# A change to a kernel

A Trainium2 kernel in Tile. Each change is traced through the code before it is run; then its result is given, and at the end why.

## The inputs

The reference program's inputs, by name, type and shape:

~~~text
L0_attn_x: float32 [2, 2048, 256]
L0_attn_Wq: float32 [256, 256]
L0_attn_Wk: float32 [256, 256]
L0_attn_Wv: float32 [256, 512]
L0_attn_Wg: float32 [256, 512]
L0_attn_Wgk1: float32 [256, 16]
L0_attn_Wgk2: float32 [16, 256]
L0_attn_bgk2: float32 [256]
L0_attn_Wo: float32 [512, 256]
L0_attn_g_norm_weight: float32 [128]
L0_ffn_Wr: float32 [256, 8]
L0_ffn_W1: float32 [8, 256, 384]
L0_ffn_W2: float32 [8, 384, 256]
L0_ffn_W3: float32 [8, 256, 384]
L1_attn_ln_gamma: float32 [256]
L1_attn_ln_beta: float32 [256]
L1_attn_W_in: float32 [256, 1024]
L1_attn_conv_w: float32 [512, 1, 4]
L1_attn_conv_b: float32 [512]
L1_attn_A_log: float32 [16]
L1_attn_B_mat: float32 [16, 512]
L1_attn_C_mat: float32 [512, 16]
L1_attn_D_vec: float32 [512]
L1_attn_Wd: float32 [512, 512]
L1_attn_bd: float32 [512]
L1_attn_W_out: float32 [512, 256]
L1_ffn_Wq: float32 [2048, 256]
L1_ffn_keys: float32 [8, 128, 2, 128]
L1_ffn_W_in: float32 [512, 256]
L1_ffn_W_out: float32 [256, 512]
L1_ffn_in_a: float32 [4096, 256]
L1_ffn_in_b: float32 [4096, 512]
L1_ffn_out_a: float32 [4096, 512]
L1_ffn_out_b: float32 [4096, 256]
L2_attn_W_ret: float32 [256, 256]
L2_attn_b_ret: float32 [256]
L2_attn_ln1_scale: float32 [256]
L2_attn_ln1_bias: float32 [256]
L2_attn_W1: float32 [256, 1024]
L2_attn_b1: float32 [1024]
L2_attn_W2: float32 [1024, 256]
L2_attn_b2: float32 [256]
L2_attn_ln2_scale: float32 [256]
L2_attn_ln2_bias: float32 [256]
L2_ffn_k0: bool [512, 1024]
L2_ffn_k1: bool [1024, 1024]
L2_ffn_k2: bool [1024, 256]
L2_ffn_s0: float32 []
L2_ffn_s1: float32 []
L2_ffn_s2: float32 []
L3_attn_q_proj_weight: float32 [256, 256]
L3_attn_k_proj_weight: float32 [256, 256]
L3_attn_v_proj_weight: float32 [256, 256]
L3_attn_o_proj_weight: float32 [256, 256]
L3_ffn_theta: float32 [256, 256]
L3_ffn_phi: float32 [256, 256]
L3_ffn_theta_noise: float32 [256, 256]
L3_ffn_phi_noise: float32 [256, 256]
~~~

## The kernel

This version passes the check below. Parts that the changes do not touch are left out, as marked.

~~~python
from contextlib import ExitStack
import concourse.bass as bass
import concourse.tile as tile
from concourse import mybir
from concourse._compat import with_exitstack
F32 = mybir.dt.float32
U32 = mybir.dt.uint32
U8 = mybir.dt.uint8
BF16 = mybir.dt.bfloat16
F32R = mybir.dt.float32r
AF = mybir.ActivationFunctionType
ALU = mybir.AluOpType
AX = mybir.AxisListType
P = 128
B, S, D = 2, 2048, 256
T = B * S
NT = T // P
EPS = 1e-5
LEVELS = (64, 32, 16, 8, 4, 2, 1)
NEG = -1e30
TINY = 2.0 ** -116
SLOT = 2048
TB0 = 256
MB = 256
NG = 10
# ... lines 26 to 39 left out
NROW = _at
CST = {"ident": 0, "maskq": 128, "tri": 256, "sel": 384, "one16": 512, "iota8": 513, "iotab": 521,
       "iotap": 560, "low16": 561}
NCST = 562
class Ctx:
    pass
def mm(nc, out, pairs):
    n = len(pairs)
    for i, (lhsT, rhs) in enumerate(pairs):
        nc.tensor.matmul(out, lhsT, rhs, start=(i == 0), stop=(i == n - 1))
def norm(g, pool, src, dst, nt):
    nc = g.nc
    st = pool.tile([P, nt, 6], F32, name="ln_st", tag="ln_st")
    mv = pool.tile([P, nt, 2], F32, name="ln_mv", tag="ln_mv")
    for i in range(nt):
        nc.vector.bn_stats(st[:, i, :], src[:, i, :])
        nc.vector.bn_aggr(mv[:, i, :], st[:, i, :])
    rs = pool.tile([P, nt], F32, name="ln_rs", tag="ln_rs")
    nc.scalar.activation(rs, mv[:, :, 1], AF.Sqrt, bias=g.eps)
    nc.vector.reciprocal(rs, rs)
    for i in range(nt):
        nc.vector.tensor_scalar(dst[:, i, :], src[:, i, :], mv[:, i, 0:1], rs[:, i : i + 1],
                                ALU.subtract, ALU.mult)
def turn(g, src, dst, nt, scale=None, bias=None):
    nc = g.nc
    for c in range(2):
        ps = g.psum()
# ... lines 67 to 80 left out
    live = [[n, st, 0.0] for n, st in streams]
# ... lines 82 to 109 left out
def moe(g, tc, a, es, rt, r, xgd, yd):
    with tc.tile_pool(name="route2", bufs=1, side="right") as wk:
        yield from route(g, tc, a, rt, wk, r, xgd)
    mo = es.enter_context(tc.tile_pool(name="moe", bufs=2, side="right", reuse_waits="tile"))
# ... lines 114 to 123 left out
def route(g, tc, a, rt, wk, r, xgd):
# ... lines 125 to 128 left out
    cst = g.cst
    wr = wk.tile([P, 2, 8], F32, name="wr")
# ... lines 131 to 133 left out
    rows = xgd.rearrange("(p q r) d -> p q (r d)", p=P, r=6)
    for q in range(NBLK * MB // P // 6):
        nc.sync.dma_start(rows[:, q, :], zero)
    mv = wk.tile([P, NT, 2], F32, name="mv0")
    rs = wk.tile([P, NT], F32, name="rs0")
    def xnorm(t):
        xn = wk.tile([P, D], F32, name="xn0", tag="xn0", bufs=20)
# ... lines 141 to 144 left out
    for n in (0, 4, 1, 5, 2, 6, 3, 7):
        t4 = slice(4 * n, 4 * n + 4)
        st = wk.tile([P, 4, 6], F32, name="st0", tag="st0", bufs=2)
# ... lines 148 to 152 left out
        xns = [xnorm(4 * n + i) for i in range(4)]
# ... lines 154 to 158 left out
        ps = g.psum2()
# ... lines 160 to 181 left out
    ps = g.psum2()
# ... lines 183 to 209 left out
    for t in [16 * b + n for n in range(NT // 2) for b in range(2)]:
        xn = xnorm(t)
# ... lines 212 to 223 left out
    be = wk.tile([P, NBLK], F32, name="be")
# ... lines 225 to 227 left out
def expert_block(g, a, mo, r, n, xgd, yd):
    nc = g.nc
    W = mo.tile([P, 2304], F32, name="we", tag="we")
    nc.gpsimd.indirect_dma_start(W, None, a["l0_w"], bass.IndirectOffsetOnAxis(ap=r.wi[:, n : n + 1], axis=0))
    w13 = W[:, 0:1536].rearrange("p (k n) -> p k n", k=2)
    w2 = W[:, 1536:2304].rearrange("p (k n) -> p k n", k=3)
    xg = mo.tile([P, 2, D], F32, name="xg", tag="xg")
    rows = slice(n * MB, (n + 1) * MB)
    nc.sync.dma_start(xg, xgd[rows, :].rearrange("(i p) d -> p i d", p=P))
    xt = mo.tile([P, 2, MB], F32, name="xgT", tag="xgT")
    ps = g.psum2()
# ... lines 239 to 244 left out
    for c in range(3):
        ps = g.psum2()
# ... lines 247 to 249 left out
        th = mo.tile([P, MB], F32, name="th", tag="th")
        nc.scalar.activation(th, h, AF.Tanh, scale=0.5)
# ... lines 252 to 254 left out
    ps = g.psum2()
# ... lines 256 to 261 left out
class Attn0:
    def __init__(self, g, es, tc, a):
        nc = g.nc
        self.g, self.nch = g, TB0 // P
        wp = self.wp = es.enter_context(tc.tile_pool(name="gla1", bufs=1))
        self.wk = es.enter_context(tc.tile_pool(name="gla2", bufs=2))
# ... lines 268 to 292 left out
    def block(self, b, blk):
        g, nch, wk, wA, wg, wo, lm, TB = self.g, self.nch, self.wk, self.wA, self.wg, self.wo, self.lm, TB0
        nc = g.nc
        side = nc.vector if blk < 2 else nc.gpsimd
# ... lines 297 to 327 left out
        ps = g.psum()
# ... lines 329 to 337 left out
        nc.scalar.activation(la, la, AF.Exp, scale=-1.0)
# ... lines 339 to 341 left out
        nc.scalar.activation(la, la, AF.Ln, bias=g.one)
# ... lines 343 to 345 left out
        G = wk.tile([P, 2 * TB], F32, name="G", tag="G")
# ... lines 347 to 355 left out
        nc.scalar.activation(kh, kh, AF.Exp, scale=1.0 / 16)
        side.tensor_tensor(kh, kh, kT, ALU.mult)
        yield
        ps = g.psum()
# ... lines 360 to 448 left out
        rr = wk.tile([P, 4 * nch], F32, name="rr", tag="rr")
        for n in range(4 * nch):
            sq = wk.tile([P, P], F32, name="sq", tag="sq")
            nc.scalar.activation(sq, o3[:, n, :], AF.Square, accum_out=rr[:, n : n + 1])
        nc.scalar.activation(rr, rr, AF.Sqrt, bias=g.eps4, scale=4.0 / P)
# ... lines 454 to 457 left out
        py = g.psum()
# ... lines 459 to 465 left out
        xs = g.x[:, ti : ti + nch, :].rearrange("p i d -> p (i d)")
        nc.vector.tensor_tensor(xs, xs, py, ALU.add)
        yield
def layer1(g, tc, a, r):
    nc = g.nc
    TB = 256
    NB = T // TB
    with ExitStack() as es:
        L = Ctx()
        L.TB, L.nt, L.r = TB, TB // P, r
        wp = es.enter_context(tc.tile_pool(name="l1a", bufs=1, reuse_waits="tile"))
        g.w = es.enter_context(tc.tile_pool(name="w1", bufs=4, reuse_waits="tile"))
        psc = es.enter_context(tc.tile_pool(name="psc", bufs=2, space=bass.MemoryType.PSUM, reuse_waits="tile"))
        psk = es.enter_context(tc.tile_pool(name="psk", bufs=3, space=bass.MemoryType.PSUM, reuse_waits="tile"))
        psh = es.enter_context(tc.tile_pool(name="psh", bufs=3, space=bass.MemoryType.PSUM, reuse_waits="tile"))
        L.psc = lambda: psc.tile([P, 512], F32, name="ps_c", tag="m")
        L.psk = lambda: psk.tile([P, 512], F32, name="ps_k", tag="m")
        L.psh = lambda: psh.tile([P, 512], F32, name="ps_h", tag="m")
        L.bt = wp.tile([P, 4, 16], F32, name="bt")
        nc.sync.dma_start(L.bt, a["l1_bt"])
        L.ct = wp.tile([16, 512], F32, name="ct")
        nc.sync.dma_start(L.ct, a["l1_ct"])
        L.na = wp.tile([16, 1], F32, name="na")
# ... lines 489 to 491 left out
        L.inv = wp.tile([P, 2, 32], F32, name="inv")
        nc.vector.memset(L.inv[:, 0, :], 1.0 / 512)
        nc.vector.memset(L.inv[:, 1, :], -1.0 / 512)
        L.four = wp.tile([P, 16], F32, name="four")
# ... lines 496 to 498 left out
        L.wi = wload(g, "l1_wi", 2048, a["l1_wi"]).rearrange("p (k n) -> p k n", k=2)
        wk2 = wp.tile([P, 2, 2048], F32, name="wk2")
        with tc.tile_pool(name="l1q", bufs=1, reuse_waits="tile") as wq:
# ... lines 502 to 513 left out
        L.wk2 = wk2
        L.wd = wload(g, "l1_wd", 2048, a["l1_wd"]).rearrange("p (k n) -> p k n", k=4)
        wc = wload(g, "l1_wc", 2048, a["l1_wc"])
        L.wout = wc[:, 0:1024].rearrange("p (k n) -> p k n", k=4)
        L.fwi = wc[:, 1024:2048].rearrange("p (k n) -> p k n", k=2)
        L.fwo = wload(g, "l1_fwo", 1024, a["l1_fwo"])[:, :1024].rearrange("p (k n) -> p k n", k=4)
        L.wk = es.enter_context(tc.tile_pool(name="l1b", bufs=1, reuse_waits="tile"))
# ... lines 521 to 532 left out
def scan_block(g, L, k, prev):
    nc, wk, TB, nt, pp = g.nc, L.wk, L.TB, L.nt, g.pp
# ... lines 535 to 539 left out
    xb = g.x[:, ti : ti + nt, :]
    k.xn = xn = wk.tile([P, nt, D], F32, name="xn1", tag="xn1", bufs=3)
# ... lines 542 to 557 left out
        ps = L.psc()
# ... lines 559 to 568 left out
    xs = wk.tile([P, 4, TB], F32, name="xs", tag="xs")
    for m in range(4):
        nc.scalar.activation(xs[:, m, :], xr[:, m, 0:TB], AF.Identity, bias=pcol("conv_b", m),
                             scale=pcol("conv_w", 4 * m))
# ... lines 573 to 582 left out
        ps = L.psc()
# ... lines 584 to 590 left out
    nc.scalar.activation(la, la, AF.Exp, scale=-1.0)
# ... lines 592 to 594 left out
    nc.scalar.activation(lc, la, AF.Ln, bias=g.one)
# ... lines 596 to 616 left out
        ps = L.psc()
# ... lines 618 to 620 left out
            nc.vector.scalar_tensor_tensor(xs[:, m, :], xs[:, m, :], pcol("D", m),
                                           ps[:, i * TB : (i + 1) * TB], ALU.mult, ALU.add)
# ... lines 623 to 625 left out
    ps = L.psc()
# ... lines 627 to 631 left out
def norm2(g, pool, src, dst, nt):
    nc = g.nc
    st = pool.tile([P, nt, 6], F32, name="ln_st", tag="ln_st")
    mv = pool.tile([P, nt, 2], F32, name="ln_mv", tag="ln_mv")
# ... lines 636 to 638 left out
    rs = pool.tile([P, nt], F32, name="ln_rs", tag="ln_rs")
    nc.scalar.activation(rs, mv[:, :, 1], AF.Sqrt, bias=g.eps)
    nc.vector.reciprocal(rs, rs)
    mr = pool.tile([P, nt], F32, name="ln_mr", tag="ln_mr")
    nc.vector.scalar_tensor_tensor(mr, mv[:, :, 0], -1.0, rs, ALU.mult, ALU.mult)
    for i in range(nt):
        nc.scalar.activation(dst[:, i, :], src[:, i, :], AF.Identity, bias=mr[:, i : i + 1],
                             scale=rs[:, i : i + 1])
def turn2(g, psum, src, dst, nt, scale=None, bias=None):
    nc = g.nc
    for c in range(2):
        ps = psum()
        for i in range(nt):
            nc.tensor.transpose(ps[:, i * P : (i + 1) * P], src[:, i, c * P : (c + 1) * P], g.ident)
        if scale is not None:
            nc.scalar.activation(dst[:, c, :], ps[:, : nt * P], AF.Identity, bias=bias[:, c : c + 1],
                                 scale=scale[:, c : c + 1])
# ... lines 656 to 658 left out
    nc, wk, TB, nt = g.nc, L.wk, L.TB, L.nt
# ... lines 660 to 681 left out
def rows_block(g, a, L, k):
    nc, wk, nt = g.nc, L.wk, L.nt
    ti = k.tok // P
    for j in range(nt):
        tt = slice(j * P, (j + 1) * P)
        xj = g.x[:, ti + j, :]
        def fetch(tab, h, j=j):
            G = wk.tile([P, 768], F32, name="G1", tag="G1", bufs=NG)
# ... lines 690 to 696 left out
        for h in range(8):
            G = fetch("tab_in", h)
# ... lines 699 to 705 left out
        ps = L.psh()
# ... lines 707 to 715 left out
        for h in range(8):
            G = fetch("tab_out", h)
            nc.vector.tensor_tensor_reduce(scr, hs, G[:, 0:512], k.gate[:, h, j : j + 1], 0.0,
                                           ALU.mult, ALU.add, lout[:, h : h + 1])
            dg = wk.tile([P, P], F32, name="dg", tag="dg", bufs=3)
            nc.scalar.activation(dg, g.ident, AF.Copy, scale=lout[:, h : h + 1])
            nc.tensor.matmul(po[:, 0:D], dg, G[:, 512:768], start=False, stop=(h == 7))
            if h % 2:
                yield
        nc.vector.tensor_tensor(xj, xj, po[:, 0:D], ALU.add)
def layer2(g, tc, a):
    nc = g.nc
    TB = 512
    NB = T // TB
# ... lines 730 to 735 stand in the diff
        po = es.enter_context(tc.tile_pool(name="po", bufs=2, space=bass.MemoryType.PSUM, reuse_waits="tile"))
# ... lines 737 to 754 stand in the diff
        sg = wp.tile([P, 3], F32, name="sg")
        neg = wp.tile([P, 3], F32, name="sg_n")
        nc.vector.tensor_scalar(neg, sv, 0.0, None, ALU.is_lt)
        nc.vector.tensor_scalar(sg, sv, 0.0, None, ALU.is_gt)
        nc.vector.tensor_tensor(sg, sg, neg, ALU.subtract)
        L.so = wp.tile([P, 3], F32, name="so")
        nc.vector.tensor_tensor(L.so, sv, sg, ALU.mult)
        nc.vector.tensor_tensor(L.so[:, 0:1], L.so[:, 0:1], L.so[:, 1:2], ALU.mult)
        nc.vector.scalar_tensor_tensor(L.so[:, 0:1], L.so[:, 0:1], 4.0, sv[:, 2:3], ALU.mult, ALU.mult)
        sg2 = wp.tile([P, 3], F32, name="sg2")
        nc.vector.tensor_scalar(sg2, sg, 2.0, None, ALU.mult)
        b0 = wp.tile([P, 2048], F32R, name="l2_b0")
        bs = [wp.tile([P, 2048], F32R, name=f"l2_b{q + 1}") for q in range(5)]
        with tc.tile_pool(name="l2k", bufs=2, reuse_waits="tile") as pk:
# ... lines 769 to 771 left out
            nc.vector.tensor_tensor(kd, kb[:, 0, :], kb[:, 1, :], ALU.subtract)
            nc.vector.tensor_scalar(b0, kd, sg2[:, 0:1], None, ALU.mult)
            for q in range(5):
                kc = pk.tile([P, 2, 2048], U8, name="kb", tag="kb")
                nc.sync.dma_start(kc[:, 0, :], a["l2_k12"][q])
                if q < 4:
                    nc.vector.tensor_scalar(bs[q], kc[:, 0, :], sg2[:, 1:2], sg[:, 1:2], ALU.mult, ALU.subtract)
                else:
                    nc.vector.tensor_scalar(bs[q], kc[:, 0, :], 2.0, -1.0, ALU.mult, ALU.add)
        L.wk = es.enter_context(tc.tile_pool(name="l2", bufs=1, reuse_waits="tile"))
        L.b0 = b0.rearrange("p (k n) -> p k n", k=2)
        L.b1 = [bs[c // 2][:, (c % 2) * 1024 : (c % 2 + 1) * 1024] for c in range(8)]
        L.b2 = bs[4].rearrange("p (k n) -> p k n", k=8)
        blocks = [Ctx() for _ in range(NB)]
        for n, k in enumerate(blocks):
            k.tok = n * TB
        for n in range(NB + 1):
            net = binary_block(g, L, blocks[n - 1]) if n else iter(())
            if n < NB:
                for many in retention_block(g, L, blocks[n], blocks[n - 1] if n % (NB // B) else None):
                    for _ in range(many):
                        next(net, None)
# ... lines 794 to 800 stand in the diff
        return g.pp[:, PP[name] + i : PP[name] + i + 1]
    ti = k.tok // P
    xb = g.x[:, ti : ti + nt, :]
    xn = wk.tile([P, nt, D], F32, name="xn2", tag="xn2")
    norm(g, wk, xb, xn, nt)
    yield 3
    k.xt = xt = wk.tile([P, 2, TB], F32, name="xt2", tag="xt2", bufs=2)
    turn2(g, L.pa, xn, xt, nt)
# ... lines 809 to 811 left out
    for c in range(2):
        ps = L.pa()
        mm(nc, ps, [(L.wr[:, i, c * P : (c + 1) * P], xt[:, i, :]) for i in range(2)])
        sig = wk.tile([P, TB], F32, name="sig", tag="sig", bufs=2)
        nc.scalar.activation(sig, ps, AF.Sigmoid, bias=pcol("b_ret", c))
        nc.vector.tensor_tensor_scan(ret[:, c, :], sig, L.half,
# ... lines 818 to 821 left out
    for i2 in range(2):
        ps = L.pa()
        for i in range(2):
            for c in range(2):
                ii = 2 * i2 + i
                nc.tensor.transpose(ps[:, i * D + c * P : i * D + (c + 1) * P],
                                    ret[:, c, ii * P : (ii + 1) * P], g.ident)
        xv = xn[:, 2 * i2 : 2 * i2 + 2, :].rearrange("p i d -> p (i d)")
        nc.vector.tensor_tensor(xv, xv, ps, ALU.add)
    h = wk.tile([P, nt, D], F32, name="h2", tag="h2")
    norm(g, wk, xn, h, nt)
    nc.gpsimd.tensor_tensor(h, h, row("ln1s"), ALU.mult)
    nc.gpsimd.tensor_tensor(h, h, row("ln1b"), ALU.add)
# ... lines 835 to 841 stand in the diff
    yield 1
    f = wk.tile([P, 8, TB], F32, name="f2", tag="f2")
    for m in range(8):
        ps = L.pa()
        mm(nc, ps, [(L.w1[:, i, m * P : (m + 1) * P], hT[:, i, :]) for i in range(2)])
        nc.scalar.activation(f[:, m, :], ps, AF.Gelu_apprx_tanh, bias=pcol("b1", m))
        if m % 2:
            yield 1
    nc.gpsimd.tensor_tensor(h, h, row("b2"), ALU.add)
    for i2 in range(2):
        ps = L.pa()
        for i in range(2):
            ii = 2 * i2 + i
            mm(nc, ps[:, i * D : (i + 1) * D],
               [(f[:, m, ii * P : (ii + 1) * P], L.w2[:, m, :]) for m in range(8)])
# ... lines 857 to 859 left out
    norm(g, wk, h, xn, nt)
# ... lines 861 to 864 left out
def binary_block(g, L, k):
    nc, wk, TB, nt = g.nc, L.wk, L.TB, L.nt
# ... lines 867 to 873 left out
        for part in (1, 0):
# ... lines 875 to 879 left out
        ps = L.pf()
# ... lines 881 to 885 left out
    for m in range(8):
        ps = L.pf()
        mm(nc, ps, [(wc[:, m * P : (m + 1) * P], part[:, c, :]) for part in h0[::-1] for c, wc in enumerate(L.b1)])
        h1.append(wk.tile([P, 2, TB], F32R, name="hb1", tag="hb1", bufs=3))
# ... lines 890 to 895 left out
    for i2 in range(2):
        t0 = k.tok // P + 2 * i2
        xv = g.x[:, t0 : t0 + 2, :].rearrange("p i d -> p (i d)")
        nc.vector.scalar_tensor_tensor(xv, po[i2], L.so[:, 0:1], xv, ALU.mult, ALU.add)
    yield
def polar_weights(g, a, th, an, n, cs):
    nc = g.nc
    nc.gpsimd.tensor_tensor(an[:, 0, :], th[:, 0, :], th[:, 1, :], ALU.add)
    nc.gpsimd.tensor_tensor(an[:, 1, :], th[:, 2, :], th[:, 3, :], ALU.add)
    nc.gpsimd.tensor_scalar(n[:, 0, :], an[:, 0, :], 0.15915494309189535, 0.25, ALU.mult, ALU.add)
    nc.gpsimd.tensor_scalar(n[:, 1, :], an[:, 1, :], 0.15915494309189535, None, ALU.mult)
    nc.gpsimd.tensor_scalar(n, n, 12582912.0, None, ALU.add)
    nc.gpsimd.tensor_scalar(n, n, 12582912.0, None, ALU.subtract)
    for c in (6.28125, 0.0019350051879882812, 3.019916050561733e-07):
        nc.gpsimd.tensor_scalar(th[:, 0:2, :], n, -c, None, ALU.mult)
# ... lines 911 to 966 stand in the diff
            return slice(32 * j, 32 * j + 32)
        class Group:
            pass
        pieces, steps = [], []
        now = 0
        def later(when, f, on_pe):
            (pieces if on_pe else steps).append((now + when, f))
        def group(n8):
            G = Group()
# ... lines 976 to 981 stand in the diff
        def qk(G):
            def piece(n):
                def go():
# ... lines 985 to 991 stand in the diff
                    for j in range(4):
                        nc.sync.dma_start(G.kT[32 * j : 32 * j + 16, c], both[32 * j + 16 : 32 * j + 32, :])
                    G.made = n + 1
                return go
            return [piece(n) for n in range(8)]
        def values(b):
# ... lines 998 to 1005 stand in the diff
            return [tile_of(t) for t in range(NQ)]
        def fold(G, n):
            mn = mns[n % 2]
            def one():
                nc.vector.tensor_reduce(mn.rearrange("p t (j e) -> p t j e", e=32)[:, :, :, 16],
                                        G.mp[:, 4 * n : 4 * n + 4], AX.X, ALU.min)
            def two():
                ps = f_tile()
                for i in range(4):
                    nc.tensor.transpose(ps[:, i * P : (i + 1) * P], mn[:, i, :], g.ident)
                qv = G.qT[:, n * 512 : (n + 1) * 512]
                nc.vector.tensor_tensor(qv, qv, ps, ALU.add)
                assert G.folded == n
                G.folded = n + 1
            later(0, one, False)
            later(3, two, True)
        def divide(G, qb, av, end):
            odd = G.n % 2
            if odd:
                sv = wb.tile([P, 512], F32, name="sv", tag="sv")
            else:
                sv = wb.tile([P, 512], F32, name=f"se{qb}", tag=f"se{qb}", bufs=1)
                ses[qb] = sv
            nc.scalar.copy(sv, av)
            rr = rrs[qb % 2]
            rt = wb.tile([P, 16], F32, name="rt", tag="rt")
            def deal(back):
                for j in range(4):
                    few, all_ = (rr if back else sv)[32 * j + 16 : 32 * j + 17, :], rt[row(j), :]
# ... lines 1035 to 1038 left out
            def over():
                ps = f_tile()
                mm(nc, ps, [(sel, rr)])
                nc.vector.tensor_tensor(sv, sv, ps, ALU.mult)
                if odd:
                    join()
            def over_at_once():
                ps = f_tile()
                mm(nc, ps, [(sel, sv)])
                for i in range(4):
                    c = slice(i * P, (i + 1) * P)
                    nc.vector.reciprocal(rr[:, c], ps[:, c])
                    nc.vector.tensor_tensor(sv[:, c], sv[:, c], rr[:, c], ALU.mult)
                join()
            def join():
                for j in range(4):
                    q = (nc.sync, nc.scalar)[j % 2] if end else nc.sync
                    q.dma_start(ses[qb][32 * j + 16 : 32 * j + 32, :], sv[32 * j : 32 * j + 16, :])
            t0 = G.b * NQ + 4 * qb
            def prod(i2):
                def go():
                    se = ses[qb]
                    ps = f_tile()
                    for i in range(2):
                        ii = 2 * i2 + i
                        mm(nc, ps[:, i * D : (i + 1) * D], [(se[:, ii * P : (ii + 1) * P], wo[:, G.hg // 2, :])])
                    xv = g.x[:, t0 + 2 * i2 : t0 + 2 * i2 + 2, :].rearrange("p i d -> p (i d)")
# ... lines 1066 to 1074 stand in the diff
                return go
            if end:
                later(0, over_at_once, True)
                later(1, prod(0), True)
                later(1, prod(1), True)
                return
            deal(False)
            later(4, invert, False)
            later(8, over, True)
# ... lines 1084 to 1086 left out
        def units_e():
            return [(qb, kt, 512 - max(0, kt - 4 * qb) * P)
                    for qb in range(4) for kt in list(range(4 * qb, 4 * qb + 4)) + list(range(4 * qb))]
        def units_m():
            u = []
            for n in range(4):
                u += [(4 * n + i, n, (i + 1) * P) for i in (3, 2, 1, 0)]
# ... lines 1094 to 1108 stand in the diff
                qb, kt, w = ue[u]
                qi, ch, w2 = um[u]
                assert w == w2
                c0 = 512 - w
                pts = [None] * 4
                assert not ge or ge.folded > qb
                assert not gm or gm.made > qi // 2
                for wave, (he, hm) in enumerate([((0, 1), (2, 3)), ((2, 3), (0, 1))] if both
                                                else [((0, 1, 2, 3),) * 2]):
                    step = 1 if both else 2
                    te = [e_tile().rearrange("p (o n) -> p o n", n=512) for _ in he[::step]] if ge else []
                    tm = [m_tile().rearrange("p (o n) -> p o n", n=512) for _ in hm[::step]] if gm else []
                    def e_score(i):
                        j = he[i]
                        nc.tensor.matmul(te[i // step][:, i % step, c0:512], ge.kT[row(j), kt * P : (kt + 1) * P],
                                         ge.qT[row(j), qb * 512 + c0 : (qb + 1) * 512], start=True, stop=True)
                    def m_score(i):
                        j = hm[i]
                        nc.tensor.matmul(tm[i // step][:, i % step, 0:w], gm.qT[row(j), qi * P : (qi + 1) * P],
# ... lines 1128 to 1151 left out
                    now += 1
                    if wave == 0 and held:
                        held()
                        held = None
                    for n, (when, f) in enumerate(steps):
                        if when <= now:
# ... lines 1158 to 1161 left out
                        continue
                    left = len(ue) - u
                    ready = [n for n, (when, f) in enumerate(pieces) if when <= now]
                    if ready and not (both and len(fill) >= left):
                        pieces.pop(ready[0])[1]()
                    elif fill and both:
                        fill.pop(0)()
# ... lines 1169 to 1175 stand in the diff
                            av = v_tile()
                        assert held_of[kt] == ge.b
                        at = ge.hg * 68
                        for j in range(4):
                            nc.tensor.matmul(av[row(j), c0:512], vals[:, kt, at + 17 * j : at + 17 * j + 32], pts[j][:, c0:512],
                                             start=first, stop=last)
                        if ge.n == 3 and qb == 3:
                            later(0, v1[kt], True)
                        if last:
# ... lines 1185 to 1297 stand in the diff
            f_tile = tiles[1]
            for n8 in range(8):
# ... lines 1300 to 1315 stand in the diff
@with_exitstack
def four_layers(ctx: ExitStack, tc: tile.TileContext, a, out):
    nc = tc.nc
    g = Ctx()
    g.nc = nc
    keep = ctx.enter_context(tc.tile_pool(name="keep", bufs=1))
    g.cst = keep.tile([P, NCST], F32, name="cst")
    nc.sync.dma_start(g.cst, a["cst"])
    g.ident = g.cst[:, 0:P]
    g.x = keep.tile([P, NT, D], F32, name="x")
    xin = a["x"].rearrange("b (n p) d -> p (b n) d", p=P)
    for n in range(4):
# ... lines 1328 to 1334 stand in the diff
    g.eps = keep.tile([P, 1], F32, name="eps")
    nc.vector.memset(g.eps, EPS)
    g.one = keep.tile([P, 1], F32, name="one")
    nc.vector.memset(g.one, 1.0)
    g.eps4 = keep.tile([P, 1], F32, name="eps4")
    nc.vector.memset(g.eps4, 4 * EPS)
    es = ExitStack()
    rt = es.enter_context(tc.tile_pool(name="route", bufs=1, side="right"))
    r = Ctx()
    with tc.tile_pool(name="xT0", bufs=1) as px:
        g.xT = px.tile([P, 2, T], F32, name="xT0")
        layer0(g, tc, a, r, rt)
# ... lines 1347 to 1354 stand in the diff
    def km(w):
        k, n = w.shape
        return np.ascontiguousarray(w.reshape(k // P, P, n).transpose(1, 0, 2).reshape(P, -1))
    def cat(*ws):
        return np.concatenate(ws, axis=1)
    def pc(x):
        return x.reshape(-1, P).T
    f = np.float32
    i = np.arange(P)
    cst = np.zeros((P, NCST), f)
    cst[:, 0:128] = np.eye(P, dtype=f)
    cst[:, 128:256] = np.where(i[None, :] > i[:, None], f(NEG), f(0))
    cst[:, 256:384] = i[:, None] < i[None, :]
    cst[:, 384:512] = i[:, None] == 32 * (i[None, :] // 32) + 16
    cst[:, 512] = i % 32 == 16
    cst[:, 513:521] = np.arange(8)
    cst[:, 521:560] = np.arange(39)
    cst[:, 560] = i
# ... lines 1373 to 1432 left out
~~~

## The check

Each version is built for the chip and then run in the instruction-level simulator with its race detector on. The run must end, and the outputs must be finite and agree with the reference within bounds. A version can fail by a data race, a semaphore race, a deadlock, NaN or inf, wrong values, a read of memory that it has not written, or a refusal by the build. The simulator fills memory that was never written with NaN and refuses most reads of bytes that still belong to an earlier tile. Tile gives a tile its slot at its first write; tiles of one tag take their slots in the order in which the code first writes them, while other ready work may be reordered; a deadlock over slots is found when the kernel is built.

## Change 1, to the kernel above

~~~diff
--- before.py
+++ after.py
@@ -730,6 +730,7 @@
     with ExitStack() as es:
         L = Ctx()
         L.TB, L.nt = TB, TB // P
+        wr_ = L.wr_ = es.enter_context(tc.tile_pool(name="l2r", bufs=1, reuse_waits="tile"))
         wp = es.enter_context(tc.tile_pool(name="l2w", bufs=1, reuse_waits="tile"))
         pa = es.enter_context(tc.tile_pool(name="pa", bufs=3, space=bass.MemoryType.PSUM, reuse_waits="tile"))
         pf = es.enter_context(tc.tile_pool(name="pf", bufs=3, space=bass.MemoryType.PSUM, reuse_waits="tile"))
@@ -737,18 +738,18 @@
         L.pa = lambda: pa.tile([P, 512], F32, name="ps_a", tag="m")
         L.pf = lambda: pf.tile([P, 512], F32, name="ps_f", tag="m")
         L.po = lambda: po.tile([P, 512], F32, name="ps_o", tag="m")
-        wr = wp.tile([P, 512], F32, name="l2_wr")
+        wr = wr_.tile([P, 512], F32, name="l2_wr")
         nc.sync.dma_start(wr, a["l2_wr"])
         L.wr = wr.rearrange("p (k n) -> p k n", k=2)
-        w1 = wp.tile([P, 2048], F32, name="l2_w1")
+        w1 = wr_.tile([P, 2048], F32, name="l2_w1")
         nc.sync.dma_start(w1, a["l2_w1"])
         L.w1 = w1.rearrange("p (k n) -> p k n", k=2)
-        w2 = wp.tile([P, 2048], F32, name="l2_w2")
+        w2 = wr_.tile([P, 2048], F32, name="l2_w2")
         nc.sync.dma_start(w2, a["l2_w2"])
         L.w2 = w2.rearrange("p (k n) -> p k n", k=8)
         L.zero = wp.tile([1, 512], BF16, name="zero")
         nc.vector.memset(L.zero, 0.0)
-        L.half = wp.tile([P, TB], F32, name="half")
+        L.half = wr_.tile([P, TB], F32, name="half")
         nc.vector.memset(L.half, 0.5)
         s0 = ROW["s"]
         sv = g.rows[:, s0 : s0 + 3]
@@ -794,7 +795,7 @@
             for _ in net:
                 pass
 def retention_block(g, L, k, prev):
-    nc, wk, TB, nt = g.nc, L.wk, L.TB, L.nt
+    nc, wk, TB, nt = g.nc, L.wr_, L.TB, L.nt
     def row(name):
         return g.rows[:, ROW[name] : ROW[name] + D].unsqueeze(1).to_broadcast([P, nt, D])
     def pcol(name, i):
@@ -835,7 +836,7 @@
     yield 4
     hT = wk.tile([P, 2, TB], F32, name="hT2", tag="hT2")
     turn2(g, L.pa, h, hT, nt)
-    k.xs = [wk.tile([P, 2, TB], F32R, name=f"xs_{w}", tag=f"xs_{w}") for w in range(2)]
+    k.xs = [L.wk.tile([P, 2, TB], F32R, name=f"xs_{w}", tag=f"xs_{w}") for w in range(2)]
     for c in range(2):
         nc.scalar.copy(k.xs[0][:, c, :], xt[:, c, :])
         nc.vector.tensor_tensor(k.xs[1][:, c, :], xt[:, c, :], k.xs[0][:, c, :].bitcast(F32), ALU.subtract)
@@ -911,56 +912,46 @@
         nc.gpsimd.tensor_tensor(an, an, th[:, 0:2, :], ALU.add)
     nc.gpsimd.tensor_scalar(an[:, 0, :], an[:, 0, :], 1.5707963267948966, None, ALU.add)
     nc.gpsimd.tensor_scalar(an, an, 3.1415925, -3.1415925, ALU.min, ALU.max)
-    for w in range(2):
-        nc.scalar.activation(cs[:, :, w * D : (w + 1) * D], an[:, w, :].rearrange("p (k n) -> p k n", k=2), AF.Sin)
+    def sines():
+        for w in range(2):
+            nc.scalar.activation(cs[:, :, w * D : (w + 1) * D], an[:, w, :].rearrange("p (k n) -> p k n", k=2), AF.Sin)
+    return sines
 def layer3_attn(g, tc, a, out):
     nc = g.nc
     NQ = S // P
     with ExitStack() as es:
-        wk = es.enter_context(tc.tile_pool(name="l3a", bufs=2))
+        wk = es.enter_context(tc.tile_pool(name="l3a", bufs=2, reuse_waits="tile"))
         esf = ExitStack()
         wf = esf.enter_context(tc.tile_pool(name="l3f", bufs=2, side="right", reuse_waits="tile"))
-        w3 = es.enter_context(tc.tile_pool(name="w3", bufs=1))
-        w3a = w3.tile([P, 1024], F32, name="w3a")
+        xTs = [wk.tile([P, 2, S], F32, name="xTa", bufs=1)]
+        w3a = wk.tile([P, 1024], F32, name="w3a", bufs=1)
         nc.sync.dma_start(w3a, a["l3_wqk"])
+        xq01 = wk.tile([P, S], F32, name="xq01", tag="qT3", bufs=3)
+        kTs = [wk.tile([P, S], F32, name="kT3_0", bufs=1)]
+        w3 = es.enter_context(tc.tile_pool(name="w3", bufs=1, reuse_waits="tile"))
         w3b = w3.tile([P, 1024], F32, name="w3b")
         nc.sync.dma_start(w3b, a["l3_wvo"])
         cs = w3.tile([P, 2, 512], F32, name="cs")
         tiny = w3.tile([P, 1], F32, name="tiny")
-        nc.vector.memset(tiny, TINY)
         th = wf.tile([P, 4, 512], F32, name="th", tag="xn")
         nc.sync.dma_start(th, a["l3_th"])
         an = wf.tile([P, 4, 512], F32, name="an", tag="xn")
         an, an_n = an[:, 0:2, :], an[:, 2:4, :]
-        wb = f_tile = v_tile = None
+        wb = f_tile = v_tile = av = held = None
         wqk = w3a.rearrange("p (k n) -> p k n", k=2)
         wv = w3b[:, 0:512].rearrange("p (k n) -> p k n", k=2)
         wo = w3b[:, 512:1024].rearrange("p (h n) -> p h n", h=2)
         sel = g.cst[:, CST["sel"] : CST["sel"] + P]
         one16 = g.cst[:, CST["one16"] : CST["one16"] + 1]
         low16 = g.cst[:, CST["low16"] : CST["low16"] + 1]
-        kTs = []
-        for i in range(3):
-            kt = wk.tile([P, S], F32, name=f"kT3_{i}", bufs=1)
-            nc.gpsimd.tensor_copy(kt, one16.to_broadcast([P, S]))
-            kTs.append(kt)
+        kTs += [wk.tile([P, S], F32, name=f"kT3_{i}", bufs=1) for i in (1, 2)]
+        xTs.append(wk.tile([P, 2, S], F32, name="xTb", bufs=1))
         idb = wk.tile([P, P], BF16, name="idb", bufs=1)
-        nc.vector.tensor_copy(idb, g.ident)
         mkb = wk.tile([P, P], BF16, name="mkb", bufs=1)
-        nc.vector.tensor_copy(mkb, g.cst[:, CST["maskq"] : CST["maskq"] + P])
         vals = wk.tile([P, NQ, 288], F32, name="vals", bufs=1)
         vh = vals[:, :, 0:272].rearrange("p t (h e) -> p t h e", e=17)
-        mns, rrs = [], []
-        for i in range(2):
-            mn = wk.tile([P, 4, P], F32, name=f"mn{i}", bufs=1)
-            nc.gpsimd.memset(mn, 0.0)
-            mns.append(mn)
-        nc.gpsimd.memset(vals[:, :, 272:288], 0.0)
-        nc.gpsimd.memset(vh[:, :, :, 16:17], 1.0)
-        for i in range(2):
-            rr = wk.tile([P, 512], F32, name=f"rr3_{i}", bufs=1)
-            nc.gpsimd.memset(rr, 0.0)
-            rrs.append(rr)
+        mns = [wk.tile([P, 4, P], F32, name=f"mn{i}", bufs=1) for i in range(2)]
+        rrs = [wk.tile([P, 512], F32, name=f"rr3_{i}", bufs=1) for i in range(2)]
         held_of = [-1] * NQ
         ses = [None] * 4
         def row(j):
@@ -976,6 +967,8 @@
             G.n, G.b, G.hg = n8, n8 // 4, n8 % 4
             G.qT = wk.tile([P, S], F32, name="qT3", tag="qT3", bufs=3)
             G.kT = kTs[n8 % 3]
+            G.mp = wk.tile([P, NQ, 4, 4], F32, name="mp", tag="mp", bufs=3)
+            nc.gpsimd.memset(G.mp, -NEG)
             G.folded = 0
             G.made = 0
             return G
@@ -985,7 +978,7 @@
                     ps = f_tile()[:, 0:256]
                     c = slice(n * 256, (n + 1) * 256)
                     mm(nc, ps, [(wqk[:, k, G.hg * P : (G.hg + 1) * P],
-                                 g.xT[:, k, G.b * S + n * 256 : G.b * S + (n + 1) * 256]) for k in range(2)])
+                                 xTs[G.b][:, k, n * 256 : (n + 1) * 256]) for k in range(2)])
                     both = wk.tile([P, 256], F32, name="qk", tag="qk", bufs=2)
                     nc.scalar.copy(both, ps)
                     nc.scalar.activation(G.qT[:, c], ps, AF.Copy, scale=low16)
@@ -998,8 +991,7 @@
             def tile_of(t):
                 def go():
                     ps = f_tile()
-                    t0 = b * S + t * P
-                    mm(nc, ps[:, 0:D], [(g.xT[:, k, t0 : t0 + P], wv[:, k, :]) for k in range(2)])
+                    mm(nc, ps[:, 0:D], [(xTs[b][:, k, t * P : (t + 1) * P], wv[:, k, :]) for k in range(2)])
                     nc.scalar.copy(vh[:, t, :, 0:16], ps[:, 0:D].rearrange("p (h e) -> p h e", e=16))
                     held_of[t] = b
                 return go
@@ -1066,9 +1058,8 @@
                     if end:
                         nc.vector.tensor_tensor(xv, xv, ps, ALU.add)
                     else:
-                        yo = wb.tile([P, 512], F32, name="yo", tag="yo", bufs=1)
-                        nc.scalar.copy(yo, ps)
-                        nc.gpsimd.tensor_tensor(xv, xv, yo, ALU.add)
+                        nc.scalar.copy(sv, ps)
+                        nc.gpsimd.tensor_tensor(xv, xv, sv, ALU.add)
                     if G.hg == 3 and i2 == 1:
                         assert polar_done[t0 : t0 + 4] == [True] * 4
                         nc.sync.dma_start(out[:, t0 : t0 + 4, :], g.x[:, t0 : t0 + 4, :])
@@ -1094,15 +1085,12 @@
                 u += [(4 * n + i, ch, 512) for i in range(4) for ch in range(n)]
             return u
         def banks(name, bufs, shape=(P, 512)):
-            pool = sc.enter_context(tc.tile_pool(name=f"l3{name}", bufs=bufs, space=bass.MemoryType.PSUM))
+            pool = sc.enter_context(tc.tile_pool(name=f"l3{name}", bufs=bufs, space=bass.MemoryType.PSUM,
+                                                reuse_waits="tile"))
             return lambda: pool.tile(list(shape), F32, name=f"ps_{name}", tag=name)
         def waves(ge, gm, fill, e_tile, m_tile):
-            nonlocal now
+            nonlocal now, held
             both = ge is not None and gm is not None
-            if gm:
-                gm.mp = wk.tile([P, NQ, 4, 4], F32, name="mp", tag="mp")
-                nc.gpsimd.memset(gm.mp, -NEG)
-            av = held = None
             ue, um = units_e(), units_m()
             nf = len(fill)
             for u in range(len(ue)):
@@ -1169,7 +1157,7 @@
                     while fill and not both and len(fill) > nf * (left - 1) // len(ue):
                         fill.pop(0)()
                 if ge:
-                    def held(qb=qb, pts=pts, kt=kt, c0=c0):
+                    def held(qb=qb, pts=pts, kt=kt, c0=c0, ge=ge):
                         nonlocal av
                         first, last = kt == 4 * qb, kt == (4 * qb - 1 if qb else 3)
                         if first:
@@ -1185,113 +1173,128 @@
                             divide(ge, qb, av, ge.n == 2 * NQ // 4 - 1 and qb == 3)
                 if gm and u in (3, 11, 23, 39):
                     fold(gm, qi // 4)
-            if held:
-                held()
             for f in fill:
                 f()
         polar_done = [False] * NT
-        def polar(t8):
-            st = {}
+        def polar(b):
+            rt = []
             def part(i, w):
-                t = 8 * t8 + i
                 ps = f_tile()[:, 0:D]
-                mm(nc, ps, [(g.xT[:, k, t * P : (t + 1) * P], cs[:, k, w * D : (w + 1) * D]) for k in range(2)])
+                mm(nc, ps, [(xTs[b][:, k, i * P : (i + 1) * P], cs[:, k, w * D : (w + 1) * D]) for k in range(2)])
                 if w == 0:
-                    if i == 0:
-                        st["r"] = wk.tile([P, 8, D], F32, name="r3", tag="r3", bufs=1)
-                    nc.scalar.activation(st["r"][:, i, :], ps, AF.Square)
+                    if i % 8 == 0:
+                        rt.append(wk.tile([P, 8, D], F32, name="r3", tag="r3"))
+                    nc.scalar.activation(rt[-1][:, i % 8, :], ps, AF.Square)
                     return
-                sq = wk.tile([P, D], F32, name="sq3", tag="sq3")
+                sq = wk.tile([P, D], F32, name="sq3", tag="sq3", bufs=1)
                 nc.scalar.activation(sq, ps, AF.Square)
-                nc.gpsimd.tensor_tensor(st["r"][:, i, :], st["r"][:, i, :], sq, ALU.add)
-                if i == 7:
+                nc.gpsimd.tensor_tensor(rt[-1][:, i % 8, :], rt[-1][:, i % 8, :], sq, ALU.add)
+                if i == NQ - 1:
                     later(2, root, False)
-                    for n in range(4):
+                    for n in range(8):
                         later(3 + n, lambda n=n: add(n), False)
             def root():
-                nc.scalar.activation(st["r"], st["r"], AF.Sqrt, bias=tiny)
+                for r in rt:
+                    nc.scalar.activation(r, r, AF.Sqrt, bias=tiny)
             def add(n):
-                ts = slice(8 * t8 + 2 * n, 8 * t8 + 2 * n + 2)
-                nc.gpsimd.tensor_tensor(g.x[:, ts, :], g.x[:, ts, :], st["r"][:, 2 * n : 2 * n + 2, :], ALU.add)
+                ts = slice(b * NQ + 2 * n, b * NQ + 2 * n + 2)
+                nc.gpsimd.tensor_tensor(g.x[:, ts, :], g.x[:, ts, :], rt[n // 4][:, n % 4 * 2 : n % 4 * 2 + 2, :], ALU.add)
                 polar_done[ts] = [True] * 2
-            return [lambda i=i, w=w: part(i, w) for i in range(8) for w in range(2)]
+            return [lambda i=i, w=w: part(i, w) for i in range(NQ) for w in range(2)]
         def turned(b, n, c, xn):
             def go():
                 ps = f_tile()
                 for i in range(4):
                     nc.tensor.transpose(ps[:, i * P : (i + 1) * P], xn[:, i, c * P : (c + 1) * P], g.ident)
-                nc.scalar.copy(g.xT[:, c, b * S + n * 512 : b * S + (n + 1) * 512], ps)
+                nc.scalar.copy(xTs[b][:, c, n * 512 : (n + 1) * 512], ps)
             return go
-        def normed(b, n):
-            t0 = b * NQ + 4 * n
-            xb = g.x[:, t0 : t0 + 4, :]
-            st = {}
-            def stats(i):
-                if i == 0:
-                    st["mv"] = wf.tile([P, 3, 4], F32, name="mv3", tag="mv3")
-                    st["xn"] = wf.tile([P, 8, D], F32, name="xn3", tag="xn")
-                mv, xn = st["mv"], st["xn"]
-                nc.scalar.activation(xn[:, i, :], xb[:, i, :], AF.Copy, scale=-1.0 / D,
-                                     accum_out=mv[:, 0, i : i + 1])
-                nc.scalar.activation(xn[:, i, :], xb[:, i, :], AF.Square, bias=mv[:, 0, i : i + 1],
-                                     accum_out=mv[:, 1, i : i + 1])
-                if i == 3:
-                    nc.scalar.activation(mv[:, 1, :], mv[:, 1, :], AF.Sqrt, bias=g.eps, scale=1.0 / D)
-            def over():
-                mv, xn = st["mv"], st["xn"]
-                nc.vector.reciprocal(mv[:, 1, :], mv[:, 1, :])
-                nc.vector.tensor_tensor(mv[:, 2, :], mv[:, 0, :], mv[:, 1, :], ALU.mult)
+        def in_turn(*lists):
+            return [f for fs in zip(*lists) for f in fs]
+        gs = [group(0), group(1)]
+        sc = ExitStack()
+        f_tile = banks("x", 2)
+        qk0, qk1, v0 = qk(gs[0]), qk(gs[1]), values(0)
+        x01 = xq01.rearrange("p (n t d) -> p n t d", n=2, t=4)
+        xns = [x01[:, 0], x01[:, 1]] + [wf.tile([P, 4, D], F32, name=f"xq{n}", tag="xn1", bufs=3) for n in (2, 3)]
+        mv = wk.tile([P, NQ, 2], F32, name="mvq", bufs=1)
+        st = wk.tile([P, NQ, 6], F32, name="stq", bufs=1)
+        rs = wk.tile([P, 2, NQ], F32, name="rsq", bufs=1)
+        def scales0(a, b):
+            for t in range(a, b):
+                nc.vector.bn_stats(st[:, t, :], g.x[:, t, :])
+                nc.vector.bn_aggr(mv[:, t, :], st[:, t, :])
+            nc.scalar.activation(rs[:, 0, a:b], mv[:, a:b, 1], AF.Sqrt, bias=g.eps)
+            nc.vector.reciprocal(rs[:, 0, a:b], rs[:, 0, a:b])
+            nc.vector.scalar_tensor_tensor(rs[:, 1, a:b], mv[:, a:b, 0], -1.0, rs[:, 0, a:b], ALU.mult, ALU.mult)
+        scales0(0, 4)
+        for t in range(4):
+            nc.vector.tensor_scalar(xns[0][:, t, :], g.x[:, t, :], mv[:, t, 0:1], rs[:, 0, t : t + 1],
+                                    ALU.subtract, ALU.mult)
+        nc.gpsimd.tensor_copy(kTs[0], one16.to_broadcast([P, S]))
+        scales0(4, NQ)
+        def quarter(n):
+            for i in range(4):
+                t = 4 * n + i
+                nc.scalar.activation(xns[n][:, i, :], g.x[:, t, :], AF.Identity, bias=rs[:, 1, t : t + 1],
+                                     scale=rs[:, 0, t : t + 1])
+        for n in range(2):
+            if n:
+                quarter(1)
+            for c in range(2):
+                turned(0, n, c, xns[n])()
+            for f in qk0[2 * n : 2 * n + 2]:
+                f()
+        nc.vector.tensor_copy(idb, g.ident)
+        nc.vector.tensor_copy(mkb, g.cst[:, CST["maskq"] : CST["maskq"] + P])
+        nc.vector.memset(tiny, TINY)
+        for t in mns + rrs:
+            nc.gpsimd.memset(t, 0.0)
+        nc.gpsimd.memset(vals[:, :, 272:288], 0.0)
+        nc.gpsimd.memset(vh[:, :, :, 16:17], 1.0)
+        for t in kTs[1:]:
+            nc.gpsimd.tensor_copy(t, one16.to_broadcast([P, S]))
+        with tc.manual_schedule():
+            sines = polar_weights(g, a, th, an, an_n, cs)
+            quarter(2)
+            m1 = wf.tile([P, 3, NQ], F32, name="m1", bufs=1)
+            junk = wf.tile([P, D], F32, name="junk", bufs=1)
+            xn1 = [None] * 4
+            def stats(t):
+                xb = g.x[:, NQ + t, :]
+                nc.scalar.activation(junk, xb, AF.Copy, scale=-1.0 / D, accum_out=m1[:, 0, t : t + 1])
+                nc.scalar.activation(junk, xb, AF.Square, bias=m1[:, 0, t : t + 1], accum_out=m1[:, 1, t : t + 1])
+            def scales():
+                nc.scalar.activation(m1[:, 1, :], m1[:, 1, :], AF.Sqrt, bias=g.eps, scale=1.0 / D)
+                nc.vector.reciprocal(m1[:, 1, :], m1[:, 1, :])
+                nc.vector.tensor_tensor(m1[:, 2, :], m1[:, 0, :], m1[:, 1, :], ALU.mult)
+            def quarter1(n):
+                xn1[n] = wf.tile([P, 4, D], F32, name="xn1", tag="xn1", bufs=3)
                 for i in range(4):
-                    nc.scalar.activation(xn[:, i, :], xb[:, i, :], AF.Identity, bias=mv[:, 2, i : i + 1],
-                                         scale=mv[:, 1, i : i + 1])
-            return [lambda i=i: stats(i) for i in range(4)], over, [lambda c=c: turned(b, n, c, st["xn"])() for c in range(2)]
-        with tc.manual_schedule():
-            polar_weights(g, a, th, an, an_n, cs)
-            gs = [group(0), group(1)]
-            sc = ExitStack()
-            f_tile = banks("x", 2)
-            qk0 = qk(gs[0])
-            xns = [wf.tile([P, 4, D], F32, name=f"xq{n}", bufs=1) for n in range(4)]
-            norm(g, wf, g.x[:, 0:4, :], xns[0], 4)
-            mv = wf.tile([P, 12, 2], F32, name="mvq", bufs=1)
-            st = wf.tile([P, 12, 6], F32, name="stq", bufs=1)
-            rs = wf.tile([P, 12], F32, name="rsq", bufs=1)
-            mr = wf.tile([P, 12], F32, name="mrq", bufs=1)
-            for t in range(12):
-                nc.vector.bn_stats(st[:, t, :], g.x[:, 4 + t, :])
-                nc.vector.bn_aggr(mv[:, t, :], st[:, t, :])
-            for c in range(2):
-                turned(0, 0, c, xns[0])()
-            nc.scalar.activation(rs, mv[:, :, 1], AF.Sqrt, bias=g.eps)
-            for f in qk0[0:2]:
-                f()
-            nc.vector.reciprocal(rs, rs)
-            nc.vector.scalar_tensor_tensor(mr, mv[:, :, 0], -1.0, rs, ALU.mult, ALU.mult)
-            def quarter(n):
-                for i in range(4):
-                    t = 4 * (n - 1) + i
-                    nc.scalar.activation(xns[n][:, i, :], g.x[:, 4 + t, :], AF.Identity, bias=mr[:, t : t + 1],
-                                         scale=rs[:, t : t + 1])
-            quarter(1)
-            fill = [turned(0, 1, 0, xns[1]), turned(0, 1, 1, xns[1]), *qk0[2:4], lambda: quarter(2),
-                    turned(0, 2, 0, xns[2]), turned(0, 2, 1, xns[2]), *qk0[4:6], lambda: quarter(3),
-                    turned(0, 3, 0, xns[3]), turned(0, 3, 1, xns[3]), *qk0[6:8]]
-            v = values(0)
-            for n in range(4):
-                a, b, c = normed(1, n)
-                for i in range(4):
-                    fill += [a[i], *v[0:1]]
-                    v = v[1:]
-                fill += [b, *v[0:1], *c]
-                v = v[1:]
-            fill += v
-            fill += qk(gs[1])
+                    t = 4 * n + i
+                    nc.scalar.activation(xn1[n][:, i, :], g.x[:, NQ + t, :], AF.Identity, bias=m1[:, 2, t : t + 1],
+                                         scale=m1[:, 1, t : t + 1])
+            def both_of(f, h, *x):
+                def go():
+                    f()
+                    h(*x)
+                return go
+            first = [turned(0, 2, 0, xns[2]), both_of(turned(0, 2, 1, xns[2]), quarter, 3), *qk0[4:6],
+                     turned(0, 3, 0, xns[3]), turned(0, 3, 1, xns[3]), *qk0[6:8], *v0[0:8]]
+            first = first[:2] + [both_of(f, stats, t) for t, f in enumerate(first[2:])]
+            rest = qk1[0:8]
+            rest[0] = both_of(rest[0], stats, 14)
+            rest[1] = both_of(both_of(rest[1], stats, 15), scales)
+            rest[3] = both_of(both_of(rest[3], quarter1, 0), sines)
+            ts = [[lambda n=n, c=c: turned(1, n, c, xn1[n])() for c in range(2)] for n in range(4)]
+            for n in range(3):
+                ts[n][0] = both_of(ts[n][0], quarter1, n + 1)
+            fill = first + rest[0:5] + ts[0] + rest[5:6] + ts[1] + rest[6:7] + ts[2] + rest[7:8] + ts[3]
             waves(None, gs[0], fill, None, banks("s", 3, (P, 1024)))
             sc.close()
             esf.close()
             wb = es.enter_context(tc.tile_pool(name="l3b", bufs=2, side="right", reuse_waits="tile"))
             v1 = values(1)
-            rest = [[f for t in range(2) for f in polar(2 * b + t)] for b in range(2)]
+            parts = polar(0) + polar(1)
             sc = ExitStack()
             v_tile = banks("v", 1)
             tiles = banks("e", 3), banks("m", 4)
@@ -1300,16 +1303,20 @@
                 fill = []
                 if n8 < 6:
                     gs.append(group(n8 + 2))
-                    fill += qk(gs[n8 + 2])
+                    fill = qk(gs[n8 + 2])
+                if n8 == 0:
+                    fill = v0[8:16] + fill
                 if n8 == 7:
+                    held()
+                    held = None
                     sc.close()
                     v_tile, f_tile = banks("v", 1), banks("p", 1)
                     tiles = banks("s", 3, (P, 1024)), None
-                b = n8 // 3 if n8 < 6 else 1
-                few = rest[b][: (len(rest[b]) + (3 if not b else 7) - n8 - 1) // ((3 if not b else 7) - n8)] if n8 < 7 else []
-                rest[b] = rest[b][len(few) :]
-                fill = [f for n in range(max(len(fill), len(few))) for f in few[n : n + 1] + fill[n : n + 1]]
+                many = (4, 14, 20, 0, 16, 10, 0, 0)[n8]
+                fill += parts[:many]
+                parts = parts[many:]
                 waves(gs[n8], gs[n8 + 1] if n8 < 7 else None, fill, *tiles)
+            held()
             for when, f in steps + pieces:
                 f()
             sc.close()
@@ -1328,7 +1335,8 @@
         for b, q in enumerate((nc.scalar, nc.sync)):
             t4 = slice(16 * b + 4 * n, 16 * b + 4 * n + 4)
             q.dma_start(g.x[:, t4, :], xin[:, t4, :])
-    g.rows = keep.tile([P, NROW], F32, name="rows")
+    rows = ExitStack()
+    g.rows = rows.enter_context(tc.tile_pool(name="rows", bufs=1)).tile([P, NROW], F32, name="rows")
     nc.scalar.dma_start(g.rows, a["rows"].to_broadcast([P, NROW]))
     g.pp = keep.tile([P, NPP], F32, name="pp")
     nc.scalar.dma_start(g.pp, a["pp"])
@@ -1347,8 +1355,7 @@
     layer1(g, tc, a, r)
     es.close()
     layer2(g, tc, a)
-    px = ctx.enter_context(tc.tile_pool(name="xT", bufs=1, side="right", reuse_waits="tile"))
-    g.xT = px.tile([P, 2, T], F32, name="xT")
+    rows.close()
     layer3_attn(g, tc, a, out.rearrange("b (n p) d -> p (b n) d", p=P))
 def _layout(v):
     import numpy as np
~~~

### Trace

1. The diff, hunk by hunk.
 - Layer 2: a pool `l2r` is opened before `l2w`. `l2_wr`, `l2_w1`, `l2_w2`, `half` and the retention work tiles move to it. `xs_0` and `xs_1` stay in `L.wk`.
 - `polar_weights` returns `sines` instead of issuing the two Sin calls.
 - Layer 3 setup: `g.xT` becomes `xTa` and `xTb`. `xq01` is the first tile of tag `qT3` (3 slots). The memsets move later, and `mp` gets 3 slots and a memset in `group`.
 - `prod` reuses `sv` in place of `yo`. `av` and `held` outlive one `waves` call.
 - `polar(b)` covers 16 token tiles with two `r3` tiles. Tag `r3` goes from `bufs=1` to the pool's 2, and `sq3` goes to 1.
 - `normed` is replaced by `scales0`, `quarter`, `stats`, `scales` and `quarter1`. Fill lists are rebuilt, with polar work dealt as `(4, 14, 20, 0, 16, 10, 0, 0)`.
 - `rows` gets its own pool, closed before layer 3.

2. Layer 2. Does the binary half lose a tile? `k.xs` comes from `L.wk`, which exists before the first block. `L.half` and the weights keep their writers. `L.so` is computed in `wp` from `g.rows` long before `rows.close()`. No printed layer 3 line reads `g.rows`. Nothing here fails.

3. Start of layer 3. `xns[0]` and `xns[1]` are halves of `xq01` (2 x 4 x 256 = 2048 elements, the full row). `tensor_scalar` and `quarter(1)` write them before `turned` reads them. `qT3` first writes are xq01, gs[0], gs[1], gs[2]. The fourth needs xq01 free, and its last reads are the transposes for n=1, already issued. `kTs[0]` gets `one16` before `qk0[0]`. `kTs[1]` is filled before `qk1` runs. `tiny`, `mns`, `rrs` and the ones columns of `vals` are all set before `waves`.

4. First `waves(None, gs[0], ...)`. The fill holds 16 + 8 + 8 = 32 items over 40 units. `gm.made > qi // 2` asks for 2 at u=0 (4 made), 4 at u=4, 6 at u=12 and 8 at u=24. After u=11, 32*28//40 = 22 items remain, so 10 are done, and `qk0[4:8]` are at indices 2, 3, 6, 7. Stats 0 to 13 ride on `first[2:]`, 14 and 15 on `rest[0]` and `rest[1]`, then `scales`. `quarter1(0)` follows on `rest[3]`. Tag `xn1` goes xq2, xq3, xn1[0], xn1[1], xn1[2], xn1[3]; each reuse comes after the earlier transposes. This holds.

5. Values. `v0[8:16]` leads the fill of n8=0, and kt=8 is first wanted at u=12. Only a few fold and divide pieces compete in the first 12 units, so at least v0[8] is in. `held_of` holds. v1 pieces are queued at n=3, qb=3, in the order in which those units use `kt`.

6. `held` across calls. `ge=ge` is bound as a default, so the last product of a group goes to its own group. Before `sc.close()` in n8=7, `held()` runs and its `divide` copies `av` out. The final `held()` precedes the last pieces. Closed by those lines.

7. `sv` as scratch. ACT writes it, Pool adds it from SBUF, and PSUM is not touched by Pool. The join DMAs read it earlier; Tile orders the rewrite. Two slots: where two groups run, qb2's `sv` comes 40 steps after qb0's (20 in n8=7), whose products are queued before. No fault appears in the printed lines.

8. Polar counts. 4+14+20+0+16+10 = 64 = 2 x 32. Polar(0) indices 18 to 31 fall in n8=2, and so do indices 32 to 37, the first six parts of polar(1). Is an `r3` slot free at index 32? Polar(0) used two tiles (i=0, i=8), so the tile of polar(1), i=0 is the third and needs the first to be released. The first tile is last read by `add(3)`, since `rt[n // 4]` is `rt[0]` for n = 0 to 3.

9. Timing of that moment. In the last part, at time T, root is set for T+2 and add(0) to add(3) for T+3 to T+6. Lines 1158 to 1161 are partly left out. `len(fill) >= left`, with `left` counted in units, fits one pop per unit, hence every 2 steps. In n8=2 the fill is 8 + 20 = 28 items, and index 31 is the 22nd. Counting units from step 0, printed pieces come ready near 3, 9, 11, 17, 27, 33, 51 and 57, plus two products early on. The 22nd fill then lands near u=31, T=64, with no further piece ready before the call ends. So indices 32 and 33 follow directly at 66 and 68.

10. Queue order that results. At 66 steps run before the pop, so ACT gets root, then the Square of part(0, 0) writing the third `r3`. This waits for add(3). Pool gets add(0) at 67 and add(1) at 68. The pop at 68 issues part(0, 1), whose `nc.gpsimd.tensor_tensor(rt[-1][:, 0, :], ...)` needs that Square. add(2) and add(3) come at 69 and 70, behind it on Pool.

11. The cycle. ACT Square waits for the slot, the slot waits for add(2) and add(3), these sit behind the Pool add, and the Pool add waits for the Square. The Trainium skill's PSUM page states that the ScalarE and GpSimdE queues are strict FIFO, so neither steps around. If pops came every step, the Square would even precede root on ACT, which is a cycle as well.

12. Does the earlier code share it? There, polar and qk items alternated, so a part after the last one came at T+4 and its Pool add at T+8, behind add(3) at T+6. At the change from b=0 to b=1 the 18 fills ended well before the next call. The alternation that kept these apart is removed; `fill += parts[:many]` places them back to back.

13. What could spare it: `tc.manual_schedule()` might let the ready adds overtake the blocked Pool add. The name and the enclosing block suggest that code order is kept. The hidden step lines could also shift the times.

14. Weighing. Space cannot be totalled, as the score tiles are hidden, but `rows` and the old `xT` pool are gone. No race appears. The one fault found is the third `r3` tile in n8=2, a slot cycle that the build would be expected to report as a deadlock.

Verdict before the run: it deadlocks (chance of passing: 40 in 100).

### Result

The version deadlocked.

~~~text
DeadlockException: Deadlock detected!
Tile r3_25486 (needed by I-25487, InstActivation from kernel.py::1187) is waiting for a slot of tag 'r3' (without tag= or offset=, a tile's tag is its name) of pool 'l3a' (bufs=2); all of that tag's slots are held by r3_21947, r3_23978.
Tile ps_e_25507 (needed by I-25513, InstMatmult from kernel.py::1111) is waiting for a slot of tag 'e' of pool 'l3e' (bufs=3); all of that tag's slots are held by ps_e_25488, ps_e_25489, ps_e_25506.
If the tiles on a line above must be live at the same time, raise bufs= for their tag or give some of them another tag.
  line 1437, in kernel: nc = _build(arrays)
  line 1430, in _build: with tile.TileContext(nc) as tc:
~~~

## Trying a fix

Steps 8 to 11 of the trace found this: `r3_25486` is polar(1)'s first tile, and `r3_21947` and `r3_23978` are polar(0)'s two. The repair ends n8=2 at part 32 and deals the other six at n8=6, so `bufs=2` suffices.

~~~diff
--- before.py
+++ after.py
@@ -1313,5 +1313,5 @@
                     v_tile, f_tile = banks("v", 1), banks("p", 1)
                     tiles = banks("s", 3, (P, 1024)), None
-                many = (4, 14, 20, 0, 16, 10, 0, 0)[n8]
+                many = (4, 14, 14, 0, 16, 10, 6, 0)[n8]
                 fill += parts[:many]
                 parts = parts[many:]
~~~

4+14+14 is all of polar(0), and 16+10+6 all of polar(1). No part is dealt in n8=3, whose steps can issue every `add` of polar(0) before the third `r3` is written. No space is added. The six late parts enter an otherwise empty fill in n8=6, so `polar_done` should hold before group 7's output. The main risk is a second fault, perhaps in left-out lines, hidden behind the deadlock. Chance of passing: 85 in 100.

The patched version passed the check.

The run confirms that ending n8=2 after 32 parts lets the build order the program, which then passes the check; it was not run on a chip. It does not confirm the step numbers of step 9, which rest on left-out lines. That the adds are issued before the third `r3` is written rests on lines 1158 to 1161, which are left out too. The patch cures the fault with no added slot or dependency. The six parts taken out of n8=2 are not the six dealt at n8=6, as the try has it: indices 32 to 37 move to n8=4, and the later parts shift, so that indices 58 to 63 come at n8=6.

## Why change 1 failed

A tile takes its slot at its first write, as stated under "The check", so the last use of the tile that it replaces, and what that use needs, must not stand in an engine's queue behind that write or behind work that waits for it. That an engine does not step around a blocked instruction rests on the FIFO statement of the Trainium skill's PSUM page; that the build keeps code order here is inferred from `tc.manual_schedule()` and from the deadlock. Before the change, `rest[b]` held each batch's parts apart, so no count could run across batches; within batch 0, the alternation with qk items spaced the parts where its second `r3` was opened.

On a chip. The build stops while the instructions are being ordered, so no program exists and nothing reaches a chip.

The trace in hindsight. The verdict was right, and steps 8 to 11 decided it. Step 9 leaned on left-out lines for one pop every two steps and for u=31; the message confirms the blocked tile, not those step numbers. The result settles step 13's doubt that the adds might overtake: the build found no such order. The trace did not foresee the blocked `e` banks; the patched version builds with that pool untouched, which fits their being a consequence.

To carry over. When work is dealt into calls by a table of counts, sum the counts against the producer's group size, and check that the tile opened at a group boundary finds a slot whose last use, with what that use needs, does not stand in an engine's queue behind the new tile's first write or behind work that depends on it.
